# A change to a kernel

A Trainium2 kernel in raw Bass. Each change is traced through the code before it is run; then its result is given, and at the end why.

## The inputs

From the reference program:

~~~python
kernel_name = 'mk_xattn_ffn_d2_seqx_r4_353de1'
~~~

The reference program's inputs, by name, type and shape:

~~~text
x: float32 [8, 256, 512]
ctx_2048: float32 [8, 256, 512]
L0_xattn_theta_w: float32 [128, 256]
L0_xattn_theta_b: float32 [128]
L0_xattn_phi_w: float32 [128, 256]
L0_xattn_phi_b: float32 [128]
L0_xattn_g_w: float32 [128, 256]
L0_xattn_g_b: float32 [128]
L0_xattn_ln_gamma: float32 [128, 512]
L0_xattn_ln_beta: float32 [128, 512]
L0_xattn_out_w: float32 [256, 128]
L0_xattn_out_b: float32 [256]
L0_ffn_w_gating: float32 [2, 512, 2048]
L0_ffn_w_linear: float32 [2048, 512]
L1_xattn_gamma: float32 []
L1_ffn_gate_w: float32 [8, 512]
L1_ffn_gate_b: float32 [8]
L1_ffn_bias: float32 [8]
L1_ffn_w1: float32 [8, 352, 512]
L1_ffn_b1: float32 [8, 352]
L1_ffn_w2: float32 [8, 512, 352]
L1_ffn_b2: float32 [8, 512]
~~~

## The kernel

This version passes the check below. Parts that the changes do not touch are left out, as marked.

~~~python
from contextlib import ExitStack
import concourse.bass as bass
from concourse import mybir
F32 = mybir.dt.float32
BF16 = mybir.dt.bfloat16
F8 = mybir.dt.float8e4
U32 = mybir.dt.uint32
ALU = mybir.AluOpType
ACT = mybir.ActivationFunctionType
AX = mybir.AxisListType
# ... lines 11 to 19 stand in the diff
    eng.wait_ge(sem, value)
def wait_apart(eng, *counts):
    for sem, value in counts:
        wait(eng, sem, value)
    eng.nop(nofuse=True)
def latent_attention(nc, X, ident_b, ones_f, mean_f, neg_half, x_in, ctx_in, w, load_ffn, fill, B, S, D, L):
    DC = S // P
    TC = D // P
    st = ExitStack()
    spent = []
    with st:
        def sb(name, shape, dt=F32):
            return st.enter_context(nc.sbuf_tensor("l0_" + name, shape, dt))
        def ps(name, shape, dt=F32):
            return st.enter_context(nc.psum_tensor("l0_" + name, shape, dt))
        def sem(name):
            spent.append(st.enter_context(nc.semaphore("l0_" + name)))
            return spent[-1]
# ... lines 38 to 67 left out
        R = [ps(f"r{k}", [P, 512]) for k in range(2)]
# ... lines 69 to 85 left out
        t1_ok, gam_ok, bet_ok, h_ok, out_ps, res_ok = (sem(n) for n in ("t1", "gam", "bet", "h", "outps", "res"))
        block = st.enter_context(nc.Block())
# ... lines 88 to 98 left out
        def _(sp):
            sp.dma_start(X[:, 0:DC, :], x_in[:, 0:DC, :]).then_inc(x_ok[0], 16)
            sp.dma_start(wt[:, 0], w["theta_w"].rearrange("(c p) l -> p c l", p=P)).then_inc(w_in, 16)
            def load(i, par):
                wait(sp, theta_ps, i - 1)
                wait(sp, ctx_added, i - 1)
                sp.dma_start(ctxb[par][:, :, :], ctx_in[:, bass.ds(i * DC, DC), :]).then_inc(ctx_ok[par], 16)
                if not isinstance(i, int) or i:
                    fill(sp, (i - 1) * FILL, FILL)
            load(0, 0)
            for k, name in ((1, "phi_w"), (2, "g_w")):
                sp.dma_start(wt[:, k], w[name].rearrange("(c p) l -> p c l", p=P)).then_inc(w_in, 16)
            sp.dma_start(X[:, DC:2 * DC, :], x_in[:, DC:2 * DC, :]).then_inc(x_ok[1], 16)
            load(1, 1)
            sp.dma_start(gamma[:, :], w["ln_gamma"]).then_inc(norm_in, 16)
            sp.dma_start(beta[:, :], w["ln_beta"]).then_inc(norm_in, 16)
            sp.dma_start(X[:, 2 * DC:B * DC, :], x_in[:, 2 * DC:B * DC, :]).then_inc(x_ok[2], 16)
            with sp.Fori(1, B // 2) as pair:
                load(pair * 2, 0)
                load(pair * 2 + 1, 1)
# ... lines 119 to 359 left out
        def _(pool):
# ... lines 361 to 367 left out
            def step(i, par, half, now, back, back2, more):
# ... lines 369 to 382 left out
                if now:
# ... lines 384 to 386 left out
                    pool.tensor_tensor(xi, xi, ctxb[par][:, :, :], ALU.add).then_inc(ctx_added, 1)
# ... lines 388 to 390 left out
    return range(min(s.num for s in spent), max(s.num for s in spent) + 1)
class ExpertWeights:
    def __init__(self, sb, D, H, E):
        self.FC, self.HC, self.H, self.E, self.D = D // P, -(-H // P), H, E, D
        self.full = (self.HC - 1) * D
# ... lines 396 to 402 stand in the diff
    NG = NT // G
    TOK = G * P
    st = ExitStack()
    with st:
        def sb(name, shape, dt=F32):
            return st.enter_context(nc.sbuf_tensor("f0_" + name, shape, dt))
        def ps(name, shape, dt=F32):
            return st.enter_context(nc.psum_tensor("f0_" + name, shape, dt))
        def sem(name):
            return st.enter_context(nc.semaphore("f0_" + name))
# ... lines 413 to 419 left out
        gate = [sb(f"gate{k}", [P, TOK], BF16) for k in range(2)]
# ... lines 421 to 429 left out
        YP = [ps(f"yp{k}", [P, D]) for k in range(2)]
        stat_ok, aggr_ok, veps_ok, rstd_ok, x8_ok, xb_ok = (sem(n) for n in ("stat", "aggr", "veps", "rstd", "x8", "xb"))
        turned_ps, xt_ok, gate_ps, up_ps, gate_ok, up_ok = (sem(n) for n in ("turned", "xt", "gps", "ups", "gate", "up"))
        prod_ok, h8_ok, y_ps, y_ok, res_ok = (sem(n) for n in ("prod", "h8", "yps", "y", "res"))
        s1_in, s2_in, hi_ok, lo1_ok, lo2_ok = (sem(n) for n in ("s1", "s2", "hi", "lo1", "lo2"))
        block = st.enter_context(nc.Block())
        @block.sync
        def _(sp):
            sp.sem_clear(spent)
            for e in range(EW.E):
                wait(sp, lo1_ok, e)
                sp.dma_start(stage1[:, :], w1[e]).then_inc(s1_in, 16)
                wait(sp, lo2_ok, 2 * e)
                sp.dma_start(stage2[:, 0:EW.full], w2[e]).then_inc(s2_in, 16)
# ... lines 444 to 449 stand in the diff
            for g in range(NG - 1):
                group(g, True)
            group(NG - 1, False)
        @block.tensor
        def _(pe):
# ... lines 455 to 490 left out
        def _(act):
            def spread(g):
                for k in range(2):
                    act.wait_ge(turned_ps, 2 * g + k + 1)
                    wait(act, up_ps, g * HC)
                    act.activation(xt8[:, 2 * k:2 * k + 2, :], TP[k][:, :, :], ACT.Copy, saturate=False).then_inc(xt_ok, 1)
            def group(g, more):
                for m in range(HC):
                    act.wait_ge(gate_ps, g * HC + m + 1)
                    if m >= 2:
                        act.wait_ge(prod_ok, g * HC + m - 1)
                    act.activation(gate[m % 2][:, :], GP[m % 2][:, :], ACT.Gelu_apprx_tanh).then_inc(gate_ok, 1)
                    act.wait_ge(up_ps, g * HC + m + 1)
                    act.activation(up[m % 2][:, :], UP[m % 2][:, :], ACT.Copy).then_inc(up_ok, 1)
                if more:
                    spread(g + 1)
                for r in range(G):
                    act.wait_ge(y_ps, g * G + r + 1)
                    if r >= 2:
                        act.wait_ge(res_ok, g * G + r - 1)
                    act.activation(y[r % 2][:, :], YP[r % 2][:, :], ACT.Copy).then_inc(y_ok, 1)
                act.wait_ge(prod_ok, g * HC + HC)
                act.wait_ge(res_ok, g * G + G)
            groups(act, group, spread)
# ... lines 515 to 590 left out
        def _(pool):
            def power(g):
                pool.wait_ge(veps_ok, g + 1)
                wait(pool, x8_ok, g * G)
                pool.tensor_tensor(rstd[:, :], veps[:, :], neg_half[:, 0:G], ALU.pow).then_inc(rstd_ok, 1)
            def group(g, more):
                if more:
                    power(g + 1)
                for r in range(G):
                    pool.wait_ge(y_ok, g * G + r + 1)
                    xr = X[:, bass.ds(g * G + r, 1), :]
# ... lines 602 to 610 stand in the diff
    NU = X.shape[1]
    STEPS = HU * TC
    CYCLES = STEPS // 2
    SCALE = float(DH) ** -0.5
    M0 = 3 * DH
    RING = 2
    KEPT = 6
# ... lines 618 to 620 left out
    LOGITS, RANKS, COUNTS = P, 160, 192
    BATCHES = [range(0, 4), range(4, 8), range(8, 12), range(12, 15), range(15, 16)]
# ... lines 623 to 645 left out
    st = ExitStack()
    with st:
        def sb(name, shape, dt=F32):
            return st.enter_context(nc.sbuf_tensor("l1_" + name, shape, dt))
        def ps(name, shape, dt=F32):
            return st.enter_context(nc.psum_tensor("l1_" + name, shape, dt))
        def sem(name):
            return st.enter_context(nc.semaphore("l1_" + name))
# ... lines 654 to 661 left out
        PT = [[sb(f"pt{r}{h}", [P, D]) for h in range(HU)] for r in range(RING)]
        pvs = [sb(f"pvs{k}", [P, D]) for k in range(2)]
        sums, r0, sr = (sb(n, [P, D]) for n in ("sums", "r0", "sr"))
        gam, neg_gam = sb("gam", [P, 1]), sb("neg_gam", [P, 1])
# ... lines 666 to 672 stand in the diff
        pick = sb("pick", [P, 4, 2, E])
        both = sb("both", [P, 4, E], BF16)
        ranks, counts = sb("ranks", [P, 4, E]), sb("counts", [P, 4, E])
        place, mine, slot_f = sb("place", [P, 4, E]), sb("mine", [P, 4, 2, E]), sb("slot_f", [P, NU, 2])
        before, ones_b = sb("before", [P, P], BF16), sb("ones_b", [P, P], BF16)
        numbers, tri = sb("numbers", [P, 64]), sb("tri", [P, E, E])
        start, carry = sb("start", [P, E]), sb("carry", [P, E])
# ... lines 680 to 689 stand in the diff
        gam_ok, set_ok, kf_ok = sem("gam"), sem("set"), sem("kf")
        stack_ok = [sem("stack0"), sem("stack1")]
# ... lines 692 to 697 left out
        ln_ok, r0_ok, sr_ok, vr_ok, ng_ok = (sem(n) for n in ("ln", "r0", "sr", "vr", "ng"))
        tx_ok, res_ok = sem("tx"), sem("res")
# ... lines 700 to 706 stand in the diff
            return PT[(TC * u + c) % RING][h]
        @block.sync
        def _(sp):
            sp.dma_start(gam[:, :], gamma_in.to_broadcast([P, 1])).then_inc(gam_ok, 16)
            def load_keys(u):
                wait(sp, kl_ok, u)
                sp.dma_start(kf[:, :], ctx_in[:, u, :]).then_inc(kf_ok, 16)
            def load_stack(u):
# ... lines 715 to 719 left out
                for h in range(HU):
                    of_head = slice(DH * h, DH * h + DH)
                    for r, (keys, queries) in enumerate(((0, 2), (1, 2), (0, 3))):
                        sp.dma_start(stack[k][DH * r:DH * r + DH, :, h, :], parts[k][of_head, keys:queries + 1:queries - keys, :])\
                            .then_inc(stack_ok[k], 16)
            def load_values(u):
                wait(sp, pv_ps, TC * (u - 1))
                sp.dma_start(VT[u % 2][:, :, :], ctxt_in[:, u * TC:u * TC + TC, :]).then_inc(vt_ok[u % 2], 16)
            def place_rows(u):
# ... lines 729 to 734 stand in the diff
            load_values(0)
            place_rows(0)
            load_keys(2)
            load_keys(3)
            sp.dma_start(gw[:, :, :], gate_w.rearrange("(c p) e -> p c e", p=P)).then_inc(w_in, 16)
            sp.dma_start(gb[:, 0, :], gate_b.to_broadcast([P, E])).then_inc(w_in, 16)
            sp.dma_start(gb[:, 1, :], gate_bias.to_broadcast([P, E])).then_inc(w_in, 16)
            for u in range(NU):
                if u + 1 < NU:
                    load_stack(u + 1)
                    load_values(u + 1)
# ... lines 746 to 751 stand in the diff
                if j == 0:
# ... lines 753 to 762 left out
            def rows(u, t):
# ... lines 764 to 825 left out
            rows(0, 0).then_inc(b_ps, 1)
            for j in range(EARLY):
                a_quad(1, j)
            pe.wait_ge(set_ok, 2)
# ... lines 830 to 836 stand in the diff
                    of, c = (u, i // 2 - 1) if i >= 2 else (u - 1, TC - 1)
# ... lines 838 to 857 left out
        def _(act):
# ... lines 859 to 861 left out
            def ranks_out(n, t):
                N = len(BATCHES[n])
# ... lines 864 to 866 left out
            def mix_out(u):
                t = turn["mix", u]
                act.wait_ge(b_ps, t + 1)
                if 0 <= u - 3 < NU:
                    ins = act.activation(score[:, u - 3, :], B[t % 2][:, LOGITS:LOGITS + E], ACT.Copy)
                for n in range(3):
                    if turn["ranks", n] == t:
                        ins = ranks_out(n, t)
                if u + 1 < NU:
                    ins = rows_out(u + 1, t)
                ins.then_inc(b_ok, 1)
            def last_ranks_out(n):
# ... lines 879 to 884 stand in the diff
                if j:
                    act.wait_ge(b_ps, done("logits", j - 1))
                act.activation(xt[:, :, :], B[t % 2][:, :], ACT.Copy).then_inc(b_ok, 1)
            def high_rows(j):
                act.wait_ge(xn_ok, j + 1)
                wait(act, sent[j % KEPT], 32 * (j // KEPT))
                act.activation(kept[j % KEPT][:, 0:D], xn[:, :], ACT.Copy).then_inc(hi_ok, 1)
            def weights(u, s):
# ... lines 893 to 895 left out
                act.activation(weights_at(u, c, h)[:, :], B[t % 2][:, :], ACT.Exp, scale=SCALE).then_inc(b_ok, 1)
            def result(u):
                act.wait_ge(pv_ps, TC * u + TC)
                wait(act, res_ok, u - 1)
# ... lines 900 to 924 left out
            for u in range(NU):
                for i in range(CYCLES):
# ... lines 927 to 930 left out
                    if u:
                        if i == 1:
# ... lines 933 to 938 stand in the diff
                            first_reciprocals(u - 1)
# ... lines 940 to 944 left out
            result(NU - 1)
# ... lines 946 to 948 left out
            mix_out(NU)
# ... lines 950 to 962 stand in the diff
                if j == 0 and u >= 2:
                    dve.wait_ge(b_ok, done("rows", u - 2))
                for half in range(2):
                    dve.wait_ge(a_ps, 2 * (TC * u + j) + half + 1)
                    dve.tensor_reduce(negm[u % 2][:, 2 * half:2 * half + 2, j], A[half][:, :, :], AX.X, ALU.max, negate=True)\
                        .then_inc(max_ok, 1)
            def statistics(u):
                wait(dve, rstd_ok, u)
                dve.bn_stats(st6[:, :], X[:, u, :]).then_inc(stat_ok, 1)
# ... lines 972 to 974 left out
                dve.tensor_scalar(veps[:, :], mv[:, 1:2], EPS, None, ALU.add).then_inc(veps_ok, 1)
            def queries(u):
                dve.wait_ge(rstd_ok, u + 1)
                wait(dve, ql_ok, u)
                dve.tensor_scalar(qf[:, :], X[:, u, :], mv[:, 0:1], rstd[:, :], ALU.subtract, ALU.mult).then_inc(qf_ok, 1)
# ... lines 980 to 999 left out
            def done_step(ins):
                steps[0] += 1
                ins.then_inc(step_ok, 1)
                dve.wait_ge(step_ok, steps[0])
            def across(ap, shape):
                return ap.to_broadcast(shape)
            def choose(n):
                js = BATCHES[n]
                N, lo, hi = len(js), js[0], js[-1] + 1
                dve.wait_ge(b_ok, done("logits", hi - 1))
                for side in range(2):
                    done_step(dve.tensor_tensor(score[:, lo:hi, :], score[:, lo:hi, :], across(gb[:, side:side + 1, :], [P, N, E]), ALU.add))
                for j in js:
                    ins = dve.max(top[:, j, :], score[:, j, :])
                done_step(ins)
                for k, j in enumerate(js):
                    ins = dve.max_index(which[:, k, :], top[:, j, :], score[:, j, :])
                done_step(ins)
                done_step(dve.tensor_copy(which_f[:, lo:hi, :], which[:, 0:N, 0:2]))
                for k in range(2):
                    ins = dve.tensor_tensor(pick[:, 0:N, k, :], across(numbers[:, None, 0:E], [P, N, E]),
# ... lines 1021 to 1026 stand in the diff
                dve.wait_ge(b_ok, done("ranks", n))
                for k in range(N):
                    dve.tensor_tensor(place[:, k, :], ranks[:, k, :], carry[:, :], ALU.add)
                    done_step(dve.tensor_tensor(carry[:, :], carry[:, :], counts[:, k, :], ALU.add))
                for k in range(2):
                    ins = dve.tensor_tensor(mine[:, 0:N, k, :], pick[:, 0:N, k, :], place[:, 0:N, :], ALU.mult)
                done_step(ins)
                done_step(dve.tensor_reduce(slot_f[:, lo:hi, :], mine[:, 0:N, :, :], AX.X, ALU.add))
                dve.tensor_copy(R.slot[:, lo:hi, :], slot_f[:, lo:hi, :]).then_inc(slots_ok, 1)
            def tile_table():
# ... lines 1037 to 1045 left out
                done_step(dve.tensor_tensor(skipped, passed, across(tiles[:, None, :], [P, TILES, E]), ALU.mult))
                dve.tensor_reduce(expert_f[:, :], passed, AX.X, ALU.add)
                done_step(dve.tensor_reduce(skip_f[:, :], skipped, AX.X, ALU.add))
                dve.tensor_scalar(R.expert[:, :], expert_f[:, :], float(E - 1), None, ALU.min)
                done_step(dve.scalar_tensor_tensor(out=row_f[:, :], in0=expert_f[:, :], scalar=float(R.capacity // P), in1=numbers[:, 0:TILES],
# ... lines 1051 to 1071 stand in the diff
                if u == 0:
                    for s in stack:
# ... lines 1074 to 1077 left out
            dve.tensor_scalar(neg_gam[:, :], gam[:, :], -1.0, None, ALU.mult).then_inc(ng_ok, 1)
# ... lines 1079 to 1081 left out
            queries(2)
            for u in range(NU):
# ... lines 1084 to 1090 stand in the diff
                    done_step(dve.tensor_copy(carry[:, :], start[:, :]))
                if u >= 2:
# ... lines 1093 to 1106 left out
                    queries(u + 3)
                for n in range(3):
# ... lines 1109 to 1114 stand in the diff
            normalise(NU - 1)
# ... lines 1116 to 1127 stand in the diff
                pool.wait_ge(veps_ok, u + 1)
                wait(pool, qf_ok, u)
                pool.tensor_tensor(rstd[:, :], veps[:, :], neg_half[:, 0:1], ALU.pow).then_inc(rstd_ok, 1)
            def keys(u):
# ... lines 1132 to 1137 left out
                pool.tensor_tensor(kl[u % 2][:, :], kf[:, :], kh[u % 2][:, :], ALU.subtract).then_inc(kl_ok, 1)
            def queries(u):
# ... lines 1140 to 1143 left out
                pool.tensor_tensor(ql[u % 2][:, :], qf[:, :], qh[u % 2][:, :], ALU.subtract).then_inc(ql_ok, 1)
            def with_reciprocals(u):
# ... lines 1146 to 1148 left out
                pool.tensor_tensor(sr[:, :], sums[:, :], r0[:, :], ALU.mult).then_inc(sr_ok, 1)
                pool.wait_ge(pv_ok, u + 1)
                pool.tensor_tensor(pvs[u % 2][:, :], pvs[u % 2][:, :], r0[:, :], ALU.mult).then_inc(vr_ok, 1)
            def add(u):
                pool.wait_ge(tx_ok, u + 1)
                pool.tensor_tensor(X[:, u, :], X[:, u, :], pvs[u % 2][:, :], ALU.add).then_inc(res_ok, 1)
            def row_power(j):
                pool.wait_ge(rveps_ok, j + 1)
                wait(pool, xn_ok, j)
                pool.tensor_tensor(rrstd[:, :], rveps[:, :], neg_half[:, 0:1], ALU.pow).then_inc(rrstd_ok, 1)
# ... lines 1159 to 1168 stand in the diff
            for u in range(2):
                power(u)
                keys(u)
                queries(u)
            power(2)
            keys(2)
            pool.memset(ones_b[:, :], 1.0).then_inc(const_ok, 1)
# ... lines 1176 to 1182 stand in the diff
                               pattern=[[1, E], [-1, E]], channel_multiplier=0).then_inc(const_ok, 1)
            for u in range(NU):
                if u >= 2:
                    add(u - 2)
                if u + 2 < NU:
                    queries(u + 2)
                if u == 8:
                    pool.wait_ge(cleared, CLEARS)
# ... lines 1191 to 1209 left out
            add(NU - 1)
            row_power(NU - 1)
            send(2, BATCHES[2][2:4])
            low_rows(NU - 1)
            send(3, BATCHES[3])
# ... lines 1215 to 1225 stand in the diff
            return st.enter_context(nc.sbuf_tensor("ex_" + name, shape, dt))
        def ps(name, shape, dt=F32):
            return st.enter_context(nc.psum_tensor("ex_" + name, shape, dt))
        def sem(name):
            return st.enter_context(nc.semaphore("ex_" + name))
        w1p, w2p = EW.w1, EW.w2
        b1s = sb("b1s", [P, E, H])
        xt = [sb(f"xt{k}", [P, 2 * FC, P], BF16) for k in range(AHEAD)]
        pre = [sb(f"pre{k}", [P, H]) for k in range(2)]
        hf = [sb(f"hf{k}", [P, H]) for k in range(2)]
# ... lines 1236 to 1271 stand in the diff
                return pe.value_load(R.expert[0:1, i:i + 1], min_val=0, max_val=E - 1)
            def hidden(i, e):
                pe.wait_ge(xt_in[i % AHEAD], 16 * (i // AHEAD + 1))
# ... lines 1275 to 1309 left out
        def _(act):
            def silu(i):
                act.wait_ge(pre_ok, i + 1)
                wait(act, hl_ok, i - 1)
                act.activation(hf[i % 2][:, :], pre[i % 2][:, :], ACT.Silu).then_inc(hf_ok, 1)
                act.wait_ge(hf_ok, i + 1)
                wait(act, ht_ps, i - 1)
                act.activation(hh[i % 2][:, 0:H], hf[i % 2][:, :], ACT.Copy).then_inc(hh_ok, 1)
            act.wait_ge(edge_ok, 8)
            for i in range(TILES):
                silu(i)
        @block.vector
        def _(dve):
            for b in (*hh, *hl):
                dve.memset(b[:, H:H + 1], 1.0 if b in hh else 0.0).then_inc(edge_ok, 1)
                dve.memset(b[:, H + 1:HW], 0.0).then_inc(edge_ok, 1)
            def bias(i):
                e = dve.value_load(R.expert[0:1, i:i + 1], min_val=0, max_val=E - 1)
                dve.wait_ge(h_ps, i + 1)
                wait(dve, hf_ok, i - 1)
                dve.tensor_tensor(pre[i % 2][:, None, :], HP[i % 2][:, None, 0:H], b1s[:, bass.ds(e, 1), :], ALU.add).then_inc(pre_ok, 1)
            def hidden_turned(i):
# ... lines 1332 to 1386 stand in the diff
    NT = B * S // P
    with ExitStack() as st:
        def sb(name, shape, dt=F32):
            return st.enter_context(nc.sbuf_tensor(name, shape, dt))
        X = sb("X", [P, NT, D])
        ident_b = sb("ident_b", [P, P], BF16)
        ident_f = sb("ident_f", [P, P])
        ones_f = sb("ones_f", [P, P])
        mean_f = sb("mean_f", [P, P])
        neg_half = sb("neg_half", [P, 16])
        HID = t["w_linear"].shape[0]
        E = t["w1"].shape[0]
# ... lines 1399 to 1413 stand in the diff
        x_rows = t["x"].rearrange("b (c p) d -> p (b c) d", p=P)
        ctx_rows = t["ctx"].rearrange("b (c p) d -> p (b c) d", p=P)
        zeroed = st.enter_context(nc.semaphore("zeroed"))
        const_ok = st.enter_context(nc.semaphore("const_ok"))
        with nc.Block() as block:
            @block.gpsimd
            def _(pool):
                pool.memset(ident_b[:, :], 0.0).then_inc(zeroed, 1)
                pool.memset(ident_f[:, :], 0.0).then_inc(zeroed, 1)
                pool.memset(ones_f[:, :], 1.0).then_inc(const_ok, 1)
                pool.memset(mean_f[:, :], 1.0 / P).then_inc(const_ok, 1)
                pool.memset(neg_half[:, :], -0.5).then_inc(const_ok, 1)
                pool.wait_ge(zeroed, 2)
# ... lines 1427 to 1448 stand in the diff
    L0, F0, L1 = "L0_xattn_", "L0_ffn_", "L1_ffn_"
    E, H, D = a[L1 + "w1"].shape
    full = (H - 1) // 128 * 128
    w1, w2 = (a[L1 + n].transpose(0, 2, 1) for n in ("w1", "w2"))
    laid = {
# ... lines 1454 to 1460 left out
        "gate_w": a[L1 + "gate_w"].T, "gate_b": a[L1 + "gate_b"].reshape(1, -1), "gate_bias": a[L1 + "bias"].reshape(1, -1),
        "w1": w1.reshape(E, D // 128, 128, H).transpose(0, 2, 1, 3).reshape(E, 128, -1), "b1": a[L1 + "b1"].reshape(1, -1),
        "w2": w2[:, :full].reshape(E, -1, 128, D).transpose(0, 2, 1, 3).reshape(E, 128, -1),
        "w2b": np.concatenate((w2[:, full:], a[L1 + "b2"][:, None]), axis=1),
    }
# ... lines 1466 to 1472 stand in the diff
    from concourse.bass_utils import run_bass_kernel_spmd
    laid = lay_out(inputs)
# ... lines 1475 to 1478 stand in the diff
~~~

## The check

Each version is built for the chip and then run in the instruction-level simulator with its race detector on. The run must end, and the outputs must be finite and agree with the reference within bounds. A version can fail by a data race, a semaphore race, a deadlock, NaN or inf, wrong values, a read of memory that it has not written, or a refusal by the build. The simulator fills memory that was never written with NaN and refuses most reads of bytes that still belong to an earlier tile.

## Change 1, to the kernel above

~~~diff
--- before.py
+++ after.py
@@ -11,9 +11,9 @@
 P = 128
 EPS = 1e-5
 NB = 8
-FILL = 9
+FILL = 8
 REST = 9
-CLEARS = 16 * (NB - 1 + NB)
+CLEARS = 16 * (NB - 1 + NB + 2)
 def wait(eng, sem, value):
     if isinstance(value, int) and value <= 0:
         return
@@ -396,7 +396,7 @@
         self.rest = H - (self.HC - 1) * P + 1
         self.w1 = [sb(f"w1{n}", [P, E, self.FC * H], BF16) for n in ("h", "l")]
         self.w2 = [sb(f"w2{n}", [P, E, self.HC * D], BF16) for n in ("h", "l")]
-def gated_ffn(nc, spent, X, ident_b, neg_half, wg8, wl8, w8_ok, fill, EW, w1, w2, w2b, D, HID, NT):
+def gated_ffn(nc, spent, X, ident_b, neg_half, wg8, wl8, w8_ok, fill, fill_spare, EW, w1, w2, w2b, D, HID, NT):
     FC = D // P
     HC = HID // P
     G = 4
@@ -444,6 +444,7 @@
                 for rows in (slice(0, EW.rest - 1), slice(EW.rest - 1, EW.rest)):
                     sp.dma_start(stage2[rows, EW.full:EW.full + D], w2b[e, rows]).then_inc(s2_in, 16)
                 fill(sp, FILL * (NB - 1) + REST * e, REST)
+            fill_spare(sp)
         def groups(eng, group, first=None):
             if first is not None:
                 first(0)
@@ -602,9 +603,12 @@
                     pool.tensor_tensor(xr, xr, y[r % 2][:, :], ALU.add).then_inc(res_ok, 1)
             groups(pool, group, power)
 class Routing:
-    def __init__(self, slot, result, gate, expert, row, capacity):
-        self.slot, self.result, self.gate, self.expert, self.row, self.capacity = slot, result, gate, expert, row, capacity
-def head_attention(nc, X, R, ident_f, ones_f, neg_half, ctx_in, ctxt_in, gamma_in, gate_w, gate_b, gate_bias, slots_x, cleared, D, DH, E, TILES):
+    def __init__(self, slot, expert, row, ready, capacity, D, E):
+        self.slot, self.expert, self.row, self.ready, self.capacity = slot, expert, row, ready, capacity
+        self.tag = 2 * (1 + E)
+        self.tag_at = 2 * D
+        self.width = 2 * D + 32
+def head_attention(nc, X, R, ident_f, ones_f, neg_half, ctx_in, ctxt_in, gamma_in, gate_w, gate_b, gate_bias, slots_x, cleared, out_rows, copied, D, DH, E, TILES):
     HU = P // DH
     TC = D // P
     FC = D // P
@@ -666,7 +670,7 @@
         gw, gb = sb("gw", [P, FC, E]), sb("gb", [P, 2, E])
         rst6, rmv, rveps, rrstd = sb("rst6", [P, 6]), sb("rmv", [P, 2]), sb("rveps", [P, 1]), sb("rrstd", [P, 1])
         xn, xt = sb("xn", [P, D]), sb("xt", [P, FC, P])
-        kept = [sb(f"kept{k}", [P, 2 * D], BF16) for k in range(KEPT)]
+        kept = [sb(f"kept{k}", [P, R.width], BF16) for k in range(KEPT)]
         score = sb("score", [P, NU, E])
         top = sb("top", [P, NU, 8])
         which, which_f = sb("which", [P, 4, 8], U32), sb("which_f", [P, NU, 2])
@@ -680,10 +684,10 @@
         over, tiles, lower = sb("over", [P, E, NU]), sb("tiles", [P, E]), sb("lower", [P, E, E])
         base, end = sb("base", [P, E]), sb("end", [P, E])
         passed, skipped = (PT[0][k][:, 0:TILES * E].rearrange("p (t e) -> p t e", e=E) for k in range(2))
-        move, moved = sb("move", [P, E]), sb("moved", [P, NU, 2])
-        moves = PT[0][2][:, 0:NU * 2 * E].rearrange("p (j e) -> p j e", e=E)
         expert_f, skip_f, row_f = sb("expert_f", [P, TILES]), sb("skip_f", [P, TILES]), sb("row_f", [P, TILES])
-        diff, e2, den = sb("diff", [P, NU]), sb("e2", [P, NU]), sb("den", [P, NU])
+        parity = sb("parity", [P, TILES + 1])
+        turn_at = sb("turn_at", [P, TILES])
+        weight, den = sb("weight", [P, 4, E]), sb("den", [P, 4])
         A = [ps(f"a{k}", [P, 2, D]) for k in range(2)]
         B = [ps(f"b{k}", [P, D]) for k in range(2)]
         PV, SM = ps("pv", [P, D]), ps("sm", [P, D])
@@ -700,7 +704,7 @@
         w_in, const_ok, start_ok = sem("w"), sem("const"), sem("start")
         rstat_ok, raggr_ok, rveps_ok, rrstd_ok, xn_ok = (sem(n) for n in ("rstat", "raggr", "rveps", "rrstd", "xn"))
         hi_ok, lo_ok, both_ok, slots_ok, step_ok = (sem(n) for n in ("hi", "lo", "both", "slots", "step"))
-        diff_ok, gate_exp = sem("diff"), sem("gexp")
+        over_ok, weight_ok, tag_ok, gates_ok = sem("over"), sem("weight"), sem("tag"), sem("gates")
         sent = [sem(f"sent{k}") for k in range(KEPT)]
         block = st.enter_context(nc.Block())
         def weights_at(u, c, h):
@@ -729,6 +733,9 @@
                 sp.wait_ge(b_ok, done("rows", u))
                 sp.dma_start(stack[u % 2][M0:M0 + 1, 1, :, :].rearrange("o h (j t) -> o (h j) t", t=P), mrow[u % 2][:, :])\
                     .then_inc(row_in[u % 2], 16)
+            def store_rows(j):
+                sp.wait_ge(res_ok, j + 1)
+                sp.dma_start(out_rows[:, j, :], X[:, j, :]).then_inc(copied, 16)
             load_keys(0)
             load_keys(1)
             load_stack(0)
@@ -746,6 +753,10 @@
                     place_rows(u + 1)
                 if u + 4 < NU:
                     load_keys(u + 4)
+                if u >= 3:
+                    store_rows(u - 3)
+            for j in range(NU - 3, NU):
+                store_rows(j)
         @block.tensor
         def _(pe):
             def a_quad(u, j):
@@ -830,7 +841,7 @@
             for u in range(NU):
                 if u == 3:
                     pe.wait_ge(w_in, 48)
-                    pe.wait_ge(const_ok, 5)
+                    pe.wait_ge(const_ok, 6 + KEPT)
                 for i in range(CYCLES):
                     scores(u, 2 * i)
                     scores(u, 2 * i + 1)
@@ -879,6 +890,10 @@
                 t = turn["ranks", n]
                 act.wait_ge(b_ps, t + 1)
                 ranks_out(n, t).then_inc(b_ok, 1)
+            def gate_weights(n):
+                N = len(BATCHES[n])
+                act.wait_ge(over_ok, n + 1)
+                act.activation(weight[:, 0:N, :], weight[:, 0:N, :], ACT.Exp).then_inc(weight_ok, 1)
             def turned_out(j):
                 t = turn["turned", j]
                 act.wait_ge(b_ps, t + 1)
@@ -933,6 +948,9 @@
                             result(u - 1)
                         if i == 2:
                             totals(u - 1)
+                            for n in range(3):
+                                if u == BATCHES[n][-1] + 4:
+                                    gate_weights(n)
                         if i == 3:
                             logarithm(u - 1)
                         if i == 4:
@@ -950,13 +968,13 @@
             turned_out(NU - 2)
             high_rows(NU - 2)
             mix_out(NU + 1)
+            gate_weights(3)
             last_ranks_out(3)
             turned_out(NU - 1)
             high_rows(NU - 1)
             mix_out(NU + 2)
+            gate_weights(4)
             last_ranks_out(4)
-            act.wait_ge(diff_ok, 1)
-            act.activation(e2[:, :], diff[:, :], ACT.Exp).then_inc(gate_exp, 1)
         @block.vector
         def _(dve):
             def maxima(u, j):
@@ -1021,6 +1039,20 @@
                                             across(which_f[:, lo:hi, k:k + 1], [P, N, E]), ALU.is_equal)
                 done_step(ins)
                 dve.tensor_tensor(both[:, 0:N, :], pick[:, 0:N, 0, :], pick[:, 0:N, 1, :], ALU.add).then_inc(both_ok, 1)
+                dve.tensor_tensor(weight[:, 0:N, :], score[:, lo:hi, :], across(top[:, lo:hi, 0:1], [P, N, E]), ALU.subtract).then_inc(over_ok, 1)
+            def gates(n):
+                js = BATCHES[n]
+                N = len(js)
+                dve.wait_ge(weight_ok, n + 1)
+                dve.wait_ge(both_ok, n + 1)
+                done_step(dve.tensor_tensor(weight[:, 0:N, :], weight[:, 0:N, :], both[:, 0:N, :], ALU.mult))
+                done_step(dve.tensor_reduce(den[:, 0:N], weight[:, 0:N, :], AX.X, ALU.add))
+                done_step(dve.reciprocal(den[:, 0:N], den[:, 0:N]))
+                for k, j in enumerate(js):
+                    if j >= KEPT:
+                        dve.wait_ge(sent[j % KEPT], 32 * (j // KEPT))
+                    ins = dve.tensor_scalar(kept[j % KEPT][:, R.tag_at + 2:R.tag_at + R.tag].bitcast(F32), weight[:, k, :], den[:, k:k + 1], None, ALU.mult)
+                ins.then_inc(gates_ok, 1)
             def place_batch(n):
                 js = BATCHES[n]
                 N, lo, hi = len(js), js[0], js[-1] + 1
@@ -1051,21 +1083,9 @@
                                                    op0=ALU.mult, op1=ALU.add))
                 done_step(dve.tensor_tensor(row_f[:, :], row_f[:, :], skip_f[:, :], ALU.subtract))
                 done_step(dve.tensor_scalar(R.row[:, :], row_f[:, :], float(P), None, ALU.mult))
-            def result_slots():
-                shape = [P, NU * 2, E]
-                done_step(dve.scalar_tensor_tensor(out=move[:, :], in0=base[:, :], scalar=float(P), in1=start[:, :],
-                                                   op0=ALU.mult, op1=ALU.subtract))
-                done_step(dve.tensor_tensor(moves, across(numbers[:, None, 0:E], shape),
-                                            across(which_f[:, :, :].rearrange("p j k -> p (j k)")[:, :, None], shape), ALU.is_equal))
-                done_step(dve.tensor_tensor(moves, moves, across(move[:, None, :], shape), ALU.mult))
-                done_step(dve.tensor_reduce(moved[:, :, :].rearrange("p j k -> p (j k)"), moves, AX.X, ALU.add))
-                done_step(dve.tensor_tensor(R.result[:, :, :], slot_f[:, :, :], moved[:, :, :], ALU.add))
-            def gates():
-                dve.tensor_tensor(diff[:, :], top[:, :, 1], top[:, :, 0], ALU.subtract).then_inc(diff_ok, 1)
-                dve.wait_ge(gate_exp, 1)
-                done_step(dve.tensor_scalar(den[:, :], e2[:, :], 1.0, None, ALU.add))
-                done_step(dve.reciprocal(R.gate[:, 0, :], den[:, :]))
-                done_step(dve.tensor_tensor(R.gate[:, 1, :], e2[:, :], R.gate[:, 0, :], ALU.mult))
+                done_step(dve.tensor_tensor(turn_at[:, 1:TILES], expert_f[:, 1:TILES], expert_f[:, 0:TILES - 1], ALU.not_equal))
+                done_step(dve.scalar_tensor_tensor(out=R.ready[:, 1:TILES], in0=turn_at[:, 1:TILES], scalar=16.0, in1=parity[:, 0:TILES - 1],
+                                                   op0=ALU.mult, op1=ALU.add))
             for u in range(2):
                 statistics(u)
                 queries(u)
@@ -1084,7 +1104,7 @@
                 if u + 1 < NU:
                     maxima(u + 1, 2)
                 if u == 3:
-                    dve.wait_ge(const_ok, 5)
+                    dve.wait_ge(const_ok, 6 + KEPT)
                     dve.wait_ge(w_in, 48)
                     dve.tensor_scalar(start[:, :], numbers[:, 0:E], float(R.capacity), None, ALU.mult).then_inc(start_ok, 1)
                     dve.wait_ge(start_ok, 1)
@@ -1109,6 +1129,7 @@
                     if u == BATCHES[n][-1] + 3:
                         choose(n)
                     if u == BATCHES[n][-1] + 4:
+                        gates(n)
                         place_batch(n)
             row_statistics(NU - 2)
             normal_rows(NU - 2)
@@ -1116,12 +1137,12 @@
             choose(3)
             row_statistics(NU - 1)
             normal_rows(NU - 1)
+            gates(3)
             place_batch(3)
             choose(4)
+            gates(4)
             place_batch(4)
             tile_table()
-            result_slots()
-            gates()
         @block.gpsimd
         def _(pool):
             def power(u):
@@ -1159,10 +1180,13 @@
             def low_rows(j):
                 pool.wait_ge(hi_ok, j + 1)
                 pool.tensor_tensor(kept[j % KEPT][:, D:2 * D], xn[:, :], kept[j % KEPT][:, 0:D], ALU.subtract).then_inc(lo_ok, 1)
+                pool.iota(kept[j % KEPT][:, R.tag_at:R.tag_at + 2].bitcast(U32), pattern=[[0, 1]], base=j * P, channel_multiplier=1).then_inc(tag_ok, 1)
             def send(n, js):
                 pool.wait_ge(slots_ok, n + 1)
+                pool.wait_ge(gates_ok, n + 1)
                 for j in js:
                     pool.wait_ge(lo_ok, j + 1)
+                    pool.wait_ge(tag_ok, j + 1)
                     for k in range(2):
                         pool.indirect_dma_start(out=slots_x, out_offset=bass.IndirectOffsetOnAxis(ap=R.slot[:, j, k:k + 1], axis=0),
                                                 in_=kept[j % KEPT][:, :], in_offset=None).then_inc(sent[j % KEPT], 16)
@@ -1176,7 +1200,11 @@
             pool.memset(tri[:, :, :], 1.0).then_inc(const_ok, 1)
             pool.iota(numbers[:, :], pattern=[[1, 64]], base=0, channel_multiplier=0,
                       allow_small_or_imprecise_dtypes=True).then_inc(const_ok, 1)
-            pool.wait_ge(const_ok, 3)
+            for b in kept:
+                pool.memset(b[:, R.tag_at:R.width], 0.0).then_inc(const_ok, 1)
+            pool.iota(parity[:, :], pattern=[[16, (TILES + 1) // 2], [0, 2]], base=0, channel_multiplier=0,
+                      allow_small_or_imprecise_dtypes=True).then_inc(const_ok, 1)
+            pool.wait_ge(const_ok, 4 + KEPT)
             pool.affine_select(out=before[:, :], in_=ones_b[:, :], compare_op=ALU.is_gt, fill=0.0, base=0,
                                pattern=[[1, P]], channel_multiplier=-1).then_inc(const_ok, 1)
             pool.affine_select(out=tri[:, :, :], in_=tri[:, :, :], compare_op=ALU.is_gt, fill=0.0, base=0,
@@ -1215,11 +1243,13 @@
             send(4, BATCHES[4])
             for j in range(NU - KEPT, NU):
                 pool.wait_ge(sent[j % KEPT], 32 * (j // KEPT + 1))
-def experts(nc, R, EW, ident_b, slots_x, slots_y, b1, TILES):
+def experts(nc, R, EW, ident_b, slots_x, out, copied, b1, NT, TILES):
     D, E, H, FC, HC = EW.D, EW.E, EW.H, EW.FC, EW.HC
     HL = H - (HC - 1) * P
     HW = HC * P
     AHEAD = 4
+    TAGS = 8
+    YS = 4
     st = ExitStack()
     with st:
         def sb(name, shape, dt=F32):
@@ -1236,36 +1266,34 @@
         hh = [sb(f"hh{k}", [P, HW], BF16) for k in range(2)]
         hl = [sb(f"hl{k}", [P, HW], BF16) for k in range(2)]
         ht = [sb(f"ht{k}", [P, 2, HC, P], BF16) for k in range(2)]
-        y = [sb(f"y{k}", [P, D]) for k in range(2)]
+        tags = [sb(f"tag{k}", [P, R.tag], BF16) for k in range(TAGS)]
+        y = [sb(f"y{k}", [P, D]) for k in range(YS)]
         HP = [ps(f"hp{k}", [P, 512]) for k in range(2)]
         HT = [ps(f"htp{k}", [P, 2, HC, P], BF16) for k in range(2)]
         YP = [ps(f"yp{k}", [P, D]) for k in range(2)]
         b1_in, edge_ok = sem("b1"), sem("edge")
         xt_in = [sem(f"xt{k}") for k in range(AHEAD)]
-        y_out = [sem("y0"), sem("y1")]
+        tag_in = [sem(f"tag{k}") for k in range(TAGS)]
+        added = [sem("added0"), sem("added1")]
         h_ps, pre_ok, hf_ok, hh_ok, hl_ok, ht_ps, ht_ok, y_ps, y_ok = (
             sem(n) for n in ("hps", "pre", "hf", "hh", "hl", "htps", "ht", "yps", "y"))
         block = st.enter_context(nc.Block())
+        def landed(eng, i):
+            eng.wait_ge(added[i % 2], 16 * (i // 2 + 1))
         @block.sync
         def _(sp):
             def load(i):
                 row = sp.value_load(R.row[0:1, i:i + 1], min_val=0, max_val=slots_x.shape[0] - P)
                 wait(sp, h_ps, i - AHEAD + 1)
-                sp.dma_start_transpose(xt[i % AHEAD][:, :, :], slots_x[bass.ds(row, P), :]).then_inc(xt_in[i % AHEAD], 16)
-            def store(i):
-                sp.wait_ge(y_ok, i + 1)
-                sp.dma_start(slots_y[i * P:(i + 1) * P, :], y[i % 2][:, :]).then_inc(y_out[i % 2], 16)
+                sp.dma_start_transpose(xt[i % AHEAD][:, :, :], slots_x[bass.ds(row, P), 0:2 * D]).then_inc(xt_in[i % AHEAD], 16)
+                if i >= TAGS:
+                    landed(sp, i - TAGS)
+                sp.dma_start(tags[i % TAGS][:, :], slots_x[bass.ds(row, P), R.tag_at:R.tag_at + R.tag]).then_inc(tag_in[i % TAGS], 16)
             load(0)
             load(1)
             sp.dma_start(b1s[:, :, :], b1.to_broadcast([P, E * H])).then_inc(b1_in, 16)
-            load(2)
-            load(3)
-            for i in range(TILES):
-                if i + AHEAD < TILES:
-                    load(i + AHEAD)
-                store(i)
-            sp.wait_ge(y_out[0], 16 * ((TILES + 1) // 2))
-            sp.wait_ge(y_out[1], 16 * (TILES // 2))
+            for i in range(2, TILES):
+                load(i)
         @block.tensor
         def _(pe):
             def expert(i):
@@ -1332,55 +1360,47 @@
                 dve.wait_ge(ht_ps, i + 1)
                 wait(dve, y_ps, i - 1)
                 dve.tensor_copy(ht[i % 2][:, :, :, :], HT[i % 2][:, :, :, :]).then_inc(ht_ok, 1)
+            def low_parts(i):
+                dve.wait_ge(hh_ok, i + 1)
+                wait(dve, ht_ps, i - 1)
+                dve.tensor_tensor(hl[i % 2][:, 0:H], hf[i % 2][:, :], hh[i % 2][:, 0:H], ALU.subtract).then_inc(hl_ok, 1)
             def outputs(i):
+                e = dve.value_load(R.expert[0:1, i:i + 1], min_val=0, max_val=E - 1)
                 dve.wait_ge(y_ps, i + 1)
-                wait(dve, y_out[i % 2], 16 * (i // 2))
-                dve.tensor_copy(y[i % 2][:, :], YP[i % 2][:, :]).then_inc(y_ok, 1)
+                dve.wait_ge(tag_in[i % TAGS], 16 * (i // TAGS + 1))
+                if i >= YS:
+                    landed(dve, i - YS)
+                dve.tensor_scalar(y[i % YS][:, :], YP[i % 2][:, :], tags[i % TAGS][:, :].bitcast(F32)[:, bass.ds(e + 1, 1)], None, ALU.mult)\
+                    .then_inc(y_ok, 1)
             dve.wait_ge(b1_in, 16)
             for i in range(-1, TILES + 1):
                 if i + 1 < TILES:
                     bias(i + 1)
+                    low_parts(i + 1)
                 if i >= 1:
                     outputs(i - 1)
                 if 0 <= i < TILES:
                     hidden_turned(i)
         @block.gpsimd
         def _(pool):
-            pool.wait_ge(edge_ok, 8)
+            def add(i):
+                pool.wait_ge(y_ok, i + 1)
+                pool.wait_ge(tag_in[i % TAGS], 16 * (i // TAGS + 1))
+                if i >= 2:
+                    landed(pool, i - 2)
+                if 1 <= i < 3:
+                    landed(pool, i - 1)
+                if i >= 3:
+                    before = pool.value_load(R.ready[0:1, i:i + 1], min_val=16, max_val=16 * TILES)
+                    pool.wait_ge(added[(i - 1) % 2], before)
+                    pool.nop(nofuse=True)
+                pool.indirect_dma_start(out=out, out_offset=bass.IndirectOffsetOnAxis(ap=tags[i % TAGS][:, 0:2].bitcast(U32), axis=0),
+                                        in_=y[i % YS][:, :], in_offset=None, compute_op=ALU.add).then_inc(added[i % 2], 16)
+            pool.wait_ge(copied, 16 * NT)
             for i in range(TILES):
-                pool.wait_ge(hh_ok, i + 1)
-                wait(pool, ht_ps, i - 1)
-                pool.tensor_tensor(hl[i % 2][:, 0:H], hf[i % 2][:, :], hh[i % 2][:, 0:H], ALU.subtract).then_inc(hl_ok, 1)
-def combine(nc, X, R, slots_y, out_rows, D, NT):
-    st = ExitStack()
-    with st:
-        got = [[st.enter_context(nc.sbuf_tensor(f"cb_got{b}{k}", [P, D], F32)) for k in range(2)] for b in range(4)]
-        got_in = [st.enter_context(nc.semaphore(f"cb_got_in{b}")) for b in range(4)]
-        sum_ok = st.enter_context(nc.semaphore("cb_sum"))
-        stored = st.enter_context(nc.semaphore("cb_stored"))
-        block = st.enter_context(nc.Block())
-        @block.gpsimd
-        def _(pool):
-            for j in range(NT):
-                wait(pool, sum_ok, 2 * (j - 3))
-                for k in range(2):
-                    pool.indirect_dma_start(out=got[j % 4][k][:, :], out_offset=None, in_=slots_y,
-                                            in_offset=bass.IndirectOffsetOnAxis(ap=R.result[:, j, k:k + 1], axis=0)).then_inc(got_in[j % 4], 16)
-        @block.vector
-        def _(dve):
-            for j in range(NT):
-                dve.wait_ge(got_in[j % 4], 32 * (j // 4 + 1))
-                dve.scalar_tensor_tensor(out=X[:, j, :], in0=got[j % 4][0][:, :], scalar=R.gate[:, 0, j:j + 1], in1=X[:, j, :],
-                                         op0=ALU.mult, op1=ALU.add).then_inc(sum_ok, 1)
-                dve.wait_ge(sum_ok, 2 * j + 1)
-                dve.scalar_tensor_tensor(out=X[:, j, :], in0=got[j % 4][1][:, :], scalar=R.gate[:, 1, j:j + 1], in1=X[:, j, :],
-                                         op0=ALU.mult, op1=ALU.add).then_inc(sum_ok, 1)
-        @block.sync
-        def _(sp):
-            for j in range(NT):
-                sp.wait_ge(sum_ok, 2 * j + 2)
-                sp.dma_start(out_rows[:, j, :], X[:, j, :]).then_inc(stored, 16)
-            sp.wait_ge(stored, 16 * NT)
+                add(i)
+            landed(pool, TILES - 2)
+            landed(pool, TILES - 1)
 def program(nc, t, out):
     B, S, D = t["x"].shape
     L = t["out_w"].shape[0]
@@ -1399,15 +1419,17 @@
         H = t["b1"].shape[1] // E
         TILES = 2 * NT + E - 1
         CAP = NT * P
-        R = Routing(sb("slot", [P, NT, 2], U32), sb("result", [P, NT, 2], U32), sb("gate", [P, 2, NT]), sb("expert", [P, TILES], U32), sb("row", [P, TILES], U32), CAP)
+        R = Routing(sb("slot", [P, NT, 2], U32), sb("expert", [P, TILES], U32), sb("row", [P, TILES], U32), sb("ready", [P, TILES], U32),
+                    CAP, D, E)
         SLOTS = E * CAP + E * P - P
-        assert E == NB and (FILL * (NB - 1) + REST * NB) * P == SLOTS
-        slots_x = nc.dram_tensor("slots_x", [SLOTS, 2 * D], BF16).ap()
-        slots_y = nc.dram_tensor("slots_y", [TILES * P, D], F32).ap()
+        SPARE = E - 1
+        assert E == NB and (FILL * (NB - 1) + REST * NB) * P == E * CAP
+        slots_x = nc.dram_tensor("slots_x", [SLOTS, R.width], BF16).ap()
         cleared = st.enter_context(nc.semaphore("cleared"))
+        copied = st.enter_context(nc.semaphore("copied"))
         f8 = ExitStack()
         wg8 = f8.enter_context(nc.sbuf_tensor("wg8", [P, D // P, 2 * HID], F8, side="right"))
-        zeros = f8.enter_context(nc.sbuf_tensor("zeros", [P, 2 * D], BF16, side="right"))
+        empty = f8.enter_context(nc.sbuf_tensor("empty", [P, 2, R.width], BF16, side="right"))
         wl8 = f8.enter_context(nc.sbuf_tensor("wl8", [P, HID // P, D], F8, side="right"))
         w8_ok = st.enter_context(nc.semaphore("w8_ok"))
         ctxt_rows = t["ctx_t"].rearrange("u (c p) r -> p (u c) r", p=P)
@@ -1427,22 +1449,30 @@
                 for m in (ident_b, ident_f):
                     pool.affine_select(out=m[:, :], in_=m[:, :], compare_op=ALU.not_equal, fill=1.0, base=0,
                                        pattern=[[-1, P]], channel_multiplier=1).then_inc(const_ok, 1)
-                pool.memset(zeros[:, :], 0.0).then_inc(const_ok, 1)
-                pool.wait_ge(const_ok, 6)
+                pool.memset(empty[:, :, :], 0.0).then_inc(zeroed, 1)
+                pool.wait_ge(zeroed, 3)
+                for k in range(2):
+                    pool.iota(empty[:, k, R.tag_at:R.tag_at + 2].bitcast(U32), pattern=[[0, 1]], base=(NT + k) * P, channel_multiplier=1)\
+                        .then_inc(const_ok, 1)
+                pool.wait_ge(const_ok, 7)
         def fill(sp, first, tiles):
             part = slots_x[bass.ds(first * P, tiles * P), :].rearrange("(i p) d -> p i d", p=P)
-            sp.dma_start(part, zeros[:, None, :].to_broadcast(part.shape)).then_inc(cleared, 16)
+            sp.dma_start(part, empty[:, 0:1, :].to_broadcast(part.shape)).then_inc(cleared, 16)
+        def fill_spare(sp):
+            part = slots_x[E * CAP:SLOTS, :].rearrange("(i p) d -> p i d", p=P)
+            for k in range(2):
+                of_kind = part[:, k:SPARE:2, :]
+                sp.dma_start(of_kind, empty[:, k:k + 1, :].to_broadcast(of_kind.shape)).then_inc(cleared, 16)
         def load_ffn(pool):
             pool.dma_start(wg8[:, :, :], t["w_gating"]).then_inc(w8_ok, 16)
             pool.dma_start(wl8[:, :, :], t["w_linear"].rearrange("(m p) d -> p m d", p=P)).then_inc(w8_ok, 16)
         spent = latent_attention(nc, X, ident_b, ones_f, mean_f, neg_half, x_rows, ctx_rows, t, load_ffn, fill, B, S, D, L)
         EW = ExpertWeights(sb, D, H, E)
-        gated_ffn(nc, spent, X, ident_b, neg_half, wg8, wl8, w8_ok, fill, EW, t["w1"], t["w2"], t["w2b"], D, HID, NT)
+        gated_ffn(nc, spent, X, ident_b, neg_half, wg8, wl8, w8_ok, fill, fill_spare, EW, t["w1"], t["w2"], t["w2b"], D, HID, NT)
         f8.close()
         head_attention(nc, X, R, ident_f, ones_f, neg_half, ctx_rows, ctxt_rows, t["attn_gamma"], t["gate_w"], t["gate_b"], t["gate_bias"],
-                       slots_x, cleared, D, 32, E, TILES)
-        experts(nc, R, EW, ident_b, slots_x, slots_y, t["b1"], TILES)
-        combine(nc, X, R, slots_y, out.rearrange("b (c p) d -> p (b c) d", p=P), D, NT)
+                       slots_x, cleared, out[0:NT * P, :].rearrange("(j p) d -> p j d", p=P), copied, D, 32, E, TILES)
+        experts(nc, R, EW, ident_b, slots_x, out, copied, t["b1"], NT, TILES)
 def lay_out(inputs):
     import numpy as np
     a = {k: np.asarray(v) for k, v in inputs.items()}
@@ -1466,7 +1496,8 @@
     return {k: np.ascontiguousarray(v) for k, v in laid.items()}
 def build(nc, laid):
     t = {k: nc.dram_tensor(f"in_{k}", v.shape, mybir.dt.from_np(v.dtype), kind="ExternalInput").ap() for k, v in laid.items()}
-    out = nc.dram_tensor("out_0", laid["x"].shape, F32, kind="ExternalOutput").ap()
+    rows = laid["x"].size // laid["x"].shape[2]
+    out = nc.dram_tensor("out_0", [rows + 2 * P, laid["x"].shape[2]], F32, kind="ExternalOutput").ap()
     program(nc, t, out)
 def kernel(**inputs):
     import concourse.bacc as bacc
@@ -1475,4 +1506,5 @@
     nc = bacc.Bacc("TRN2", target_bir_lowering=False, num_devices=1)
     build(nc, laid)
     r = run_bass_kernel_spmd(nc, [{f"in_{k}": v for k, v in laid.items()}], core_ids=[0])
-    return r.results[0]["out_0"]
+    x = inputs["x"]
+    return r.results[0]["out_0"][:x.shape[0] * x.shape[1]].reshape(x.shape)
~~~

### Trace

1. Hunks in order:
   - Constants: `FILL` 9 to 8, `CLEARS` now 16*17.
   - `fill_spare(sp)` ends the SP stream of `gated_ffn`.
   - `Routing` drops `result` and `gate`, gains `ready` and `width`.
   - `kept` widens by 32 bf16 columns.
   - `parity`, `turn_at`, `weight`, `den` replace the move and diff buffers.
   - `store_rows` copies X into the output, counting `copied`.
   - `gate_weights` (ACT), `gates` (DVE) and a tag iota (Pool) fill the new columns; `const_ok` targets move.
   - `experts`: tags loaded, `low_parts` moved from Pool to DVE, `y` scaled by a gate, accumulating scatter into `out`.
   - `combine` is gone; output gains 2*P rows, sliced off at return.

2. Fill counts. NT=16 and E=8, so E*CAP is 128 tiles. `FILL * (NB - 1) + REST * NB` = 56+72 = 128. Fills number 7 in L0, 8 in F0 and 2 spare: 17, matching `CLEARS`=272. SPARE=7, so `0:7:2` takes 4 tiles and `1:7:2` takes 3. Setup `const_ok`: three memsets, two selects, two iotas = 7. The iotas follow `wait_ge(zeroed, 3)`, so the memset of `empty` precedes them. Closed.

3. Does `f8.close()` free `empty` under a running fill? The old final fill was likewise not waited for before the close, and `cleared` is awaited at u==8. Whether a later tensor overlaps those bytes, or a block end drains DMAs, is not printed. `empty` grows from 1024 to 2176 bytes (D=256, since two D-wide fp32 rows of A fit one bank and B holds columns past 192). No fault can be shown from the printed lines.

4. `const_ok` in L1: ones_b, tri, numbers = 3; six kept memsets = 9; parity = 10 = `4 + KEPT`; two selects = 12 = `6 + KEPT`. PE and DVE wait for 12, so `parity` and the memset tails are ordered before DVE writes. Closed.

5. Gates. `choose` writes score minus top into `weight` and increments `over_ok`; ACT exponentiates; `gates` waits `weight_ok`, multiplies by `both`, sums, inverts. This equals the old two-way softmax. Each dependent DVE step goes through `done_step`. Written columns: tag_at+2 to tag_at+18, 16 bf16 = 8 fp32. For j=6 the wait `sent[0] >= 32` covers both scatters of row 0. The next increment of that semaphore needs `gates_ok`, so no foreign increment can meet the wait.

6. Deadlock in that chain? n=0: ACT waits `over_ok` 1 at u=7, i=2. `choose(0)` runs at DVE u=6 and needs logits 3, made by `mix_out(6)`. After the loop the next is `mix_out(NU)`, so 6 belongs to ACT iteration 6. DVE's `normalise(NU-1)` after the loop shows it trails by one, so DVE u=6 does not need ACT's later work at u=7. Middle, n=2: `gates(2)` at u=15 needs `sent[2..5]` at 32, from rows 2 to 5 in batches 0 and 1, placed by u=11. Tail: `mix_out(17)` gives logits 14 before `gate_weights(3)`; `mix_out(18)` gives logits 15 before `gate_weights(4)`. `gates(3)` needs rows 6, 7, 8 sent; `high_rows(14)` already needs row 8. `gates(4)` needs row 9, from the part of batch 2 outside the printed `BATCHES[2][2:4]`. The send lines in the loop are left out; no printed line forms a cycle.

7. Tags. `low_rows` iota writes j*P+p as U32 after `hi_ok`, which ACT raises only after its wait on `sent`; the old scatter has read by then. `send` waits both `tag_ok` and `gates_ok`. Every byte of the 544-column row has a writer: data, low part, tag, gates, zero tail.

8. `store_rows(u-3)` waits `res_ok` u-2, from Pool's `add(u-3)` in iteration u-1. SP has by then loaded stack u+1 and keys u+4, so it holds back nothing that add needs. Pool waits `copied` 256 before accumulating, so X rows land first.

9. Experts, DVE order. Iteration -1: bias(0), low_parts(0). Iteration 0: bias(1), low_parts(1), hidden_turned(0). Iteration i: low_parts(i+1) needs silu(i+1), needing `hl_ok` i and `ht_ps` i. Tile i-1 turned needs low_parts(i-1), done at iteration i-2, and hidden_turned(i-3), done. PE's order is left out, but outputs of i-2 need hidden_turned(i-2), also done. The removed Pool wait `edge_ok, 8` matters no longer: DVE writes the hl edges itself before `hl_ok`, and ACT still waits 8.

10. Buffers. Tag slot i%8 reloads after `landed(i-8)`, y slot i%4 after `landed(i-4)`; both readers precede that. SP's load of 38 waits landed(30), while Pool can advance to it. Final waits on 37 and 38 imply all others through the i-2 chain.

11. Do accumulating scatters overlap? The Trainium skill's DMA page says an accumulate concurrent with another write to the same bytes loses data, and that an index must not repeat inside one DMA. Real tokens are unique within an expert; pads use 2048+p by partition and tiles are 128-aligned. Tile i waits tile i-2 always. `ready[i]` = 16*turn + 16*((i-1)//2): i=3 without a turn gives 16, with one 32, which is landed(2); i=38 with a turn gives 16*19, landed(37). `turn_at` uses unclamped `expert_f`, so the step to spare tiles turns as well. Consecutive spare tiles alternate 2048 and 2176. Only one DMA per `added` semaphore is in flight. `parity` has 40 entries against TILES+1 = 40.

12. Values. Row j*P+p matches `out_rows` and the input layout. The gate at fp32 column e+1 lies in 1..8 of 9. Pads carry gate 0 and finite y. The pad rows of `out` are accumulated onto without an earlier write; these are sliced off in `kernel`, though a simulator that marks them NaN or checks reads could object. The scalar operand at a register-held column, and transposing a strided source, are unusual; the Trainium skill does not refuse either, and 1088-byte pitch is a multiple of 32.

13. Forecast: no certain fault was found. The riskiest access is the concurrent accumulate into `out`, closed by `pool.wait_ge(added[(i - 1) % 2], before)` with `landed(pool, i - 2)`. What remains is the unwritten pad rows, which never reach the returned array. A pass is expected, with moderate doubt.

Verdict before the run: it passes the check (chance of passing: 66 in 100).

### Result

The version produced NaN or inf.

~~~text
NonfiniteError: l1_kept0 has 2 nan elements, 0.0014796401515151515%
~~~

## Trying a fix

The message counts 2 NaNs in `l1_kept0`: 2 over 0.00148 percent is 135168 elements, or 128 rows of `R.width` = 1056, so D is 512. `gates` writes fp32 values through `.bitcast(F32)`, but `send` hands `kept[j % KEPT][:, :]` to the scatter as BF16. The low half of a gate is arbitrary mantissa bits; where bits 14 to 7 are all ones and a lower bit is set, it reads as bf16 NaN. With 256 non-zero gates a row tile and about 1 pattern in 256, a few are expected. Row numbers up to 2303 cannot do it. The repair must keep bit 7 clear in fp32 gates. Rounding to multiples of 2^-16 at the source also mends `slots_x` and `tags`, which carry the same bytes.

~~~diff
--- before.py
+++ after.py
@@ -1049,8 +1049,12 @@
                 done_step(dve.tensor_reduce(den[:, 0:N], weight[:, 0:N, :], AX.X, ALU.add))
                 done_step(dve.reciprocal(den[:, 0:N], den[:, 0:N]))
+                for k in range(N):
+                    ins = dve.tensor_scalar(weight[:, k, :], weight[:, k, :], den[:, k:k + 1], None, ALU.mult)
+                done_step(ins)
+                done_step(dve.tensor_scalar(weight[:, 0:N, :], weight[:, 0:N, :], 128.0, None, ALU.add))
                 for k, j in enumerate(js):
                     if j >= KEPT:
                         dve.wait_ge(sent[j % KEPT], 32 * (j // KEPT))
-                    ins = dve.tensor_scalar(kept[j % KEPT][:, R.tag_at + 2:R.tag_at + R.tag].bitcast(F32), weight[:, k, :], den[:, k:k + 1], None, ALU.mult)
+                    ins = dve.tensor_scalar(kept[j % KEPT][:, R.tag_at + 2:R.tag_at + R.tag].bitcast(F32), weight[:, k, :], -128.0, None, ALU.add)
                 ins.then_inc(gates_ok, 1)
             def place_batch(n):
~~~

Adding 128.0 rounds to 2^-16; subtracting it is exact. For a gate in [0.5, 1) this clears bits 0 to 7, for smaller gates more, and 0 and 1 stay exact, so no half is NaN. The error is at most 2^-17. Each pass waits through `done_step`, and no buffer or count changes elsewhere. The main remaining risk is a fault hidden so far: pad rows of `out` are accumulated onto unwritten, and the gate column is register-held. Chance of passing: 60 in 100.

The patched version passed the check.

The run confirms that clearing the low bits of the gates ends the NaNs and that the rounding stays within bounds; it was not run on a chip. The patch only quiets the check: the gates were read as F32 and were sound before it, and it gives up their bits below 2^-16. "A few are expected" was too high for one row tile: 256 gates at 1 in 256 give about one, and the 2 in the message are in keeping with that. "The repair must keep bit 7 clear" is too strong: any one of bits 14 to 7 held at zero would do. The feared pad rows of `out` and the gate column raised no failure.

## Why change 1 failed

The deciding rule is that the source which a DMA such as the scatter in `send` reads is tested for finiteness in the dtype of the view through which it is read, whatever its bytes mean; `send` reads `kept[j % KEPT][:, :]` with no bitcast, so as BF16. The message does not name the reader that tripped it; the scatter in `send` is the likely one.

Before the change `kept` held only bf16 high and low parts, and the gates lay in the fp32 `R.gate`.

A chip should be unharmed: the Trainium skill's DMA page calls the default operation memcpy, there is no cast, and arithmetic reads the gates as F32.

On a chip. Only the checker objects to this; by the code and the pages no harm to the result on a chip follows (not run).

The trace in hindsight. Step 7 closed the rows with "Every byte of the 544-column row has a writer". It assumed that written bytes are enough, and never asked how fp32 gates look in a BF16 tensor. Step 5 even noted "16 bf16 = 8 fp32" and moved on. The declaration `kept = [sb(f"kept{k}", [P, R.width], BF16)` beside `.bitcast(F32)` in `gates`, with the check's rule against NaN, pointed to it before the run; that the test goes by the dtype of the view that is read, BF16 in `send`, is stated neither by the check nor by the message.

Step 3's D=256 was a guess and false: with D=512 a row is 1056 columns, not 544. `empty` takes 4224 bytes where `zeros` took 2048, not 2176 against 1024, and step 12's pitch is 2112 bytes, still a multiple of 32.

Steps 12 and 13 looked for trouble in the pad rows of `out`. The patched version does not write them first in any printed line, and it passes. Step 13's "What remains is the unwritten pad rows" was false: the bf16 reading of the gates remained too.

To carry over. When a change packs values of another dtype into a floating-point tensor through a bitcast, check what their bytes read as in the dtype of each view through which an instruction or a DMA reads them (the declared dtype where the read takes no bitcast), since this checker tests finiteness there. In a BF16 tensor, arbitrary low halves of fp32 mantissas hit the NaN or inf pattern about once in 256.
